# A change to a kernel

A Trainium2 kernel in raw Bass. Each change is traced through the code before it is run; then its result is given, and at the end why.

## The inputs

The reference program's inputs, by name, type and shape:

~~~text
L0_attn_x: float32 [8, 1024, 256]
L0_attn_W_dt: float32 [256, 256]
L0_attn_b_dt: float32 [256]
L0_attn_W_B: float32 [8, 256]
L0_attn_W_C: float32 [8, 256]
L0_attn_A_log: float32 [256, 8]
L0_attn_D_param: float32 [256]
L0_ffn_gate_w: float32 [15, 256]
L0_ffn_fc1_w: float32 [15, 512, 256]
L0_ffn_fc1_b: float32 [15, 512]
L0_ffn_geglu_mult: float32 [15, 256]
L0_ffn_fc2_w: float32 [15, 256, 256]
L0_ffn_fc2_b: float32 [15, 256]
L0_ffn_s_fc1_w: float32 [1024, 256]
L0_ffn_s_fc1_b: float32 [1024]
L0_ffn_s_geglu_mult: float32 [512]
L0_ffn_s_fc2_w: float32 [256, 512]
L0_ffn_s_fc2_b: float32 [256]
~~~

## The kernel

This version passes the check below. Parts that the changes do not touch are left out, as marked.

~~~python
from contextlib import ExitStack
import concourse.bass as bass
from concourse import mybir
F32 = mybir.dt.float32
I32 = mybir.dt.int32
U32 = mybir.dt.uint32
BF16 = mybir.dt.bfloat16
ALU = mybir.AluOpType
ACT = mybir.ActivationFunctionType
AX = mybir.AxisListType
ds = bass.ds
P = 128
EPS = 1e-5
DT_MID, DT_HALF = (0.1 + 0.001) / 2.0, (0.1 - 0.001) / 2.0
SHARP = 0.5
# ... lines 16 to 18 left out
NORM2_SURE = 399.9
SEG = 10
# ... lines 21 to 25 left out
def model_kernel(nc, x, W_dt_t, b_dt, W_bc_t, A_log, D_param, gate_t, fc1_t, fc1_b, mult_t, fc2_t,
                 fc2_b, s_fc1_t, s_fc1_b, s_mult, s_fc2_t, s_fc2_b, out):
    NB, T, D = x.shape
    N = A_log.shape[1]
# ... lines 30 to 33 left out
    KD = D // P
# ... lines 35 to 39 left out
    NORMS = -(-T // SEG)
    GT = 4
# ... lines 42 to 49 left out
    KEEP, EARLY = 4, 13
# ... lines 51 to 55 left out
    with ExitStack() as ctx:
        def sb(name, shape, dt=F32):
            return ctx.enter_context(nc.sbuf_tensor(name, shape, dt))
        phase_sems = []
        phase_no = [0]
        def sem(name):
            phase_sems.append(nc.alloc_semaphore(f"{name}_of{phase_no[0]}"))
            return phase_sems[-1]
# ... lines 64 to 67 left out
        def wait(eng, signal, count):
            if not isinstance(count, int) or count > 0:
                eng.wait_ge(signal, count)
# ... lines 71 to 93 left out
        bank = ctx.enter_context(nc.psum_tensor("bank", [P, 8, 512], F32))
# ... lines 95 to 102 left out
        ones = sb("ones", [P, P])
# ... lines 104 to 106 left out
        out_of_bounds = sb("out_of_bounds", [P, 1], I32)
        KS = FS // P
        GN = CH = GT * P
        LOGITS_AT = KD * E * 2 * F
        all_logits = arena_dt[:, LOGITS_AT:LOGITS_AT + TILES * (E + 1)].rearrange("p (i e) -> p i e", e=E + 1)
        with ExitStack() as part:
            def sb(name, shape, dt=F32):
                return part.enter_context(nc.sbuf_tensor(name, shape, dt))
# ... lines 115 to 117 left out
            in_bounds = sb("in_bounds", [P, NORMS])
            tanh_bias = sb("tanh_bias", [P, 1])
            dt_mid = sb("dt_mid", [P, 1])
            def first_stage(order, held):
# ... lines 122 to 127 left out
                def sb(name, shape, dt=F32):
                    return weights_part.enter_context(nc.sbuf_tensor(f"{name}_in{held}", shape, dt))
# ... lines 130 to 135 left out
                def sb(name, shape, dt=F32):
                    return load_part.enter_context(nc.sbuf_tensor(f"{name}_in{held}", shape, dt))
# ... lines 138 to 143 left out
                rstd = [sb(f"rstd{s}", [P, GT]) for s in range(2)]
                minus_mean = [sb(f"minus_mean{s}", [P, GT]) for s in range(2)]
                off = [sb(f"off{s}", [P, GT]) for s in range(2)]
# ... lines 147 to 150 left out
                mean_turned, off_made = sem("mean_turned"), sem("off_made")
# ... lines 152 to 161 left out
                with nc.Block() as block:
# ... lines 163 to 203 left out
                    def _(pool):
                        pool.memset(ident[:], 0.0).then_inc(c_made, 1)
                        pool.memset(ones[:], 1.0).then_inc(c_made, 1)
# ... lines 207 to 216 left out
                        def rstds(g, s):
# ... lines 218 to 220 left out
                            pool.tensor_scalar(rstd[s][:], meanvar[s][:, :, 1], EPS, None, ALU.add).then_inc(eps_added, 1)
# ... lines 222 to 228 left out
                            pool.tensor_tensor(off[s][:], minus_mean[s][:], rstd[s][:], ALU.mult).then_inc(off_made, 1)
                        def add_skip(g, c):
                            pool.wait_ge(dx_made, g + 1)
                            pool.tensor_tensor(xin[c][:], xin[c][:], dx[c % 2][:], ALU.add).then_inc(skip_made, 1)
                        def add_log(j, s):
# ... lines 234 to 237 left out
                            pool.tensor_tensor(dt_j, dt_j, mag[s][:], ALU.add).then_inc(sp_made, 1)
# ... lines 239 to 253 left out
                    def _(dve):
                        def measure(g, c):
# ... lines 256 to 262 left out
                            wait(dve, off_made, g - 1)
# ... lines 264 to 307 left out
                    def _(pe):
                        pe.wait_ge(c_made, 10)
                        pe.wait_ge(c_loaded, 80)
                        def turn(g, s):
                            pe.wait_ge(xn_made, g + 1)
                            wait(pe, xT_written, g)
                            for k in range(KD):
                                for i in range(GT):
                                    last = pe.transpose(bank[:, 5 + k, i:GT * P:GT], xn[s][:, i, k * P:(k + 1) * P],
                                                        ident[:])
                            last.then_inc(xn_turned, 1)
# ... lines 319 to 338 left out
                        def step(it, c, g):
                            s = c % 2
                            turn(g, s)
# ... lines 342 to 351 left out
                    def _(act):
                        act.wait_ge(c_loaded, 80)
                        act.activation(a_neg[:], a_neg[:], ACT.Tanh, scale=SHARP / (A_HALF + 1e-8)).then_inc(c_a, 1)
                        act.wait_ge(c_a, 1)
                        act.activation(a_neg[:], a_neg[:], ACT.Exp, scale=A_HALF / SHARP).then_inc(c_a, 1)
# ... lines 357 to 360 left out
                        def normalise(g, c):
                            s = c % 2
                            act.wait_ge(x_loaded[c], (g - c) * 4 + 16)
                            act.wait_ge(off_made, g + 1)
                            wait(act, xn_turned, g - 1)
                            wait(act, dx_made, g - 1)
                            for i in range(GT):
                                last = act.activation(xn[s][:, i, :], xin[c][:, i, :], ACT.Identity, bias=off[s][:, i:i + 1],
                                                      scale=rstd[s][:, i:i + 1])
                            last.then_inc(xn_made, 1)
# ... lines 371 to 375 left out
                        def logs(j, s):
# ... lines 377 to 383 left out
                            for e in range(KD):
                                last = act.activation(mag[s][:, e, :], bank[:, 2 * s + e, :], ACT.Abs, bias=bdt[:, e:e + 1])
                            last.then_inc(mag_made, 1)
                            act.wait_ge(mag_made, j + 1)
                            act.activation(mag[s][:], mag[s][:], ACT.Exp, scale=-1.0).then_inc(e_made, 1)
                            act.wait_ge(e_made, j + 1)
                            act.activation(mag[s][:], mag[s][:], ACT.Ln, bias=one_col[:, 0:1]).then_inc(l_made, 1)
                        normalise(0, 0)
                        def step(it, c, g):
                            if g + 1 < GROUPS:
                                normalise(g + 1, (g + 1) % 4)
# ... lines 395 to 405 left out
            held = KEEP * T
            gT4 = arena_x[:, 0:KD * held].rearrange("p (k b t) -> p k b t", k=KD, b=KEEP)
            dtT4 = arena_dt[:, 0:KD * held].rearrange("p (k b t) -> p k b t", k=KD, b=KEEP)
            fast_part = ExitStack()
            def sb(name, shape, dt=F32):
                return fast_part.enter_context(nc.sbuf_tensor(name, shape, dt))
            TB = T // P
            TH = T // 2
            STATES = 3
# ... lines 415 to 426 stand in the diff
            meanvar = [sb(f"meanvar2_{s}", [P, GT, 2]) for s in range(2)]
            rstd = [sb(f"rstd2_{s}", [P, GT]) for s in range(2)]
            minus_mean = sb("minus_mean2", [P, GT])
            off = [sb(f"off2_{s}", [P, GT]) for s in range(2)]
            free_x, free_dt = [KD * held], [KD * held]
# ... lines 432 to 436 left out
            tanh_z = in_arena(arena_x, free_x, KD * T).rearrange("p (k t) -> p k t", k=KD)
            xnT = [in_arena(arena_x, free_x, KD * GN).rearrange("p (k t) -> p k t", k=KD) for _ in range(2)]
            xn2 = [in_arena(arena_x, free_x, GT * D).rearrange("p (i d) -> p i d", i=GT) for _ in range(2)]
            y_acc.append(in_arena(arena_dt, free_dt, TB * D).rearrange("p (t d) -> p t d", t=TB))
            sw1 = in_arena(arena_dt, free_dt, KD * 2 * FS).rearrange("p (k f) -> p k f", k=KD)
            HIDS = 3
            hid = [in_arena(arena_dt, free_dt, 2 * GN).rearrange("p (h t) -> p h t", h=2) for _ in range(HIDS)]
            assert free_dt[0] <= LOGITS_AT
            def decay(k):
                return bank[:, 2 * k:2 * k + 2, :].rearrange("p b t -> p (b t)")
            TURN, FC, SHARED = 4, 6, 7
# ... lines 448 to 461 stand in the diff
            s_loaded, pads_made = sem("s_loaded"), sem("pads_made")
            st_made, ag_made, ep_made, mean_turned, rs_made, off_made = [sem(n) for n in (
                "st_made", "ag_made", "ep_made", "mean_turned", "rs_made", "off_made")]
            xn2_made, xn2_turned, xnT_made, logits_done, logits_kept = [sem(n) for n in (
                "xn2_made", "xn2_turned", "xnT_made", "logits_done", "logits_kept")]
            gate_done, x_done, gate_kept, x_kept = [sem(n) for n in ("gate_done", "x_done", "gate_kept", "x_kept")]
            xn2_stored, hid_stored = sems("xn2_stored"), sems("hid_stored", HIDS)
            UNITS = NB * N
            EARLY_SLOTS = EARLY * KS
            MEASURED, ROOTED, NORMALISED, TURNED, COPIED, FIRST_SLOT = 10, 12, 11, 11, 12, 12
            def group_at(j, after):
                g = (j - after) // KS
                return [g] if (j - after) % KS == 0 and 0 <= g < EARLY else []
            def slot_at(j):
                q = j - FIRST_SLOT
                return [q] if 0 <= q < EARLY_SLOTS else []
            with nc.Block() as block:
                @block.scalar
                def _(act):
                    act.preload_act_table_set("exp_and_others")
                    def clamp_dt(b):
# ... lines 483 to 485 left out
                        act.activation(dt_b, dt_b, ACT.Tanh, bias=tanh_bias[:, 0:1],
                                       scale=SHARP / (DT_HALF + 1e-8)).then_inc(dt_tanh, 1)
                    def make_dt(b):
                        act.wait_ge(dt_tanh, b + 1)
                        dt_b = dtT4[:, :, b % KEEP, :]
                        act.activation(dt_b, dt_b, ACT.Identity, bias=dt_mid[:, 0:1],
                                       scale=DT_HALF / SHARP).then_inc(dt_made, 1)
                    def tanhs(j):
# ... lines 494 to 497 left out
                        for k in range(KD):
                            last = act.activation(tanh_z[:, k, :], dtT4[:, k, b % KEEP, :], ACT.Tanh, scale=a_neg[:, k, n:n + 1])
                        last.then_inc(tanh_made, 1)
                    def exps(j, k):
                        act.wait_ge(tanh_made, j + 1)
                        wait(act, scanned, 2 * (j - 1) + k + 1)
                        act.activation(decay(k), tanh_z[:, k, :], ACT.Exp, scale=DA_HALF / SHARP).then_inc(decay_made, 1)
                    def scale_y(j):
                        b, n = j // N, j % N
                        act.wait_ge(turned, BY_PE * j + ON_ACT + 1)
                        wait(act, y_pooled, j - 1)
                        for i, t in enumerate(STEPS[ON_ACT]):
                            last = act.activation(scaled[j % 2][:, i * D:(i + 1) * D],
# ... lines 511 to 527 stand in the diff
                        act.activation(hid[q % HIDS][:, 0, :], bank[:, FC, :], ACT.Copy).then_inc(gate_kept, 1)
                    def keep_x(q):
                        i = q % KS
# ... lines 531 to 536 stand in the diff
                            wait(act, x_done, KS * (g - 1))
                            wait(act, logits_done, g - 1)
                        act.activation(xnT[g % 2][:, k, :], bank[:, SHARED, :], ACT.Copy).then_inc(xnT_made, 1)
                    clamp_dt(0)
                    make_dt(0)
                    tanhs(0)
                    exps(0, 0)
                    exps(0, 1)
                    for j in range(UNITS):
                        b, n = j // N, j % N
                        for q in slot_at(j - 2):
# ... lines 548 to 553 stand in the diff
                        for q in slot_at(j - 1):
# ... lines 555 to 565 stand in the diff
                            make_dt(b + 1)
                    for q in slot_at(UNITS - 2):
                        keep_x(q)
                    for q in slot_at(UNITS - 1):
                        keep_gate(q)
                    scale_y(UNITS - 1)
                    for q in slot_at(UNITS - 1):
                        keep_x(q)
                @block.gpsimd
                def _(pool):
                    pool.memset(all_logits, -3.0e38).then_inc(pads_made, 1)
                    def times_dt(b, k):
# ... lines 578 to 589 stand in the diff
                        wait(pool, xn2_made, g - 1)
                        pool.tensor_scalar(rstd[c][:], meanvar[c][:, :, 1], EPS, None, ALU.add).then_inc(ep_made, 1)
                        pool.wait_ge(ep_made, g + 1)
                        pool.tensor_scalar(minus_mean[:], meanvar[c][:, :, 0], -1.0, None, ALU.mult).then_inc(mean_turned, 1)
                        pool.tensor_tensor(rstd[c][:], rstd[c][:], minus_half[:].to_broadcast([P, GT]), ALU.pow)\
                            .then_inc(rs_made, 1)
# ... lines 596 to 609 stand in the diff
                            pool.wait_ge(acc_loaded[b % ACCS], 16 * (b // ACCS + 1))
                        pool.wait_ge(y_scaled, j + 1)
                        wait(pool, y_pooled, j)
                        onto = y_acc[b % ACCS][:, 6:8, :]
                        pool.tensor_tensor(onto, onto, scaled[j % 2][:].rearrange("p (t d) -> p t d", t=2), ALU.add)\
                            .then_inc(y_pooled, 1)
                    times_dt(0, 1)
                    for j in range(UNITS):
                        b, n = j // N, j % N
                        for hf in range(2):
# ... lines 620 to 644 stand in the diff
                    def turn(j, q):
                        pe.wait_ge(scanned, 2 * (j + 1))
                        if q == 1:
                            wait(pe, y_scaled, j)
                        else:
                            wait(pe, y_added, ON_DVE * j + q - (1 if q > 1 else 0))
                        for i, t in enumerate(STEPS[q]):
                            for k in range(KD):
                                last = pe.transpose(
# ... lines 654 to 667 stand in the diff
                            pe.wait_ge(xnT_made, KD * (g + 1))
                            wait(pe, x_kept, q)
                        else:
                            pe.wait_ge(gate_kept, q + 1)
                        for k in range(KD):
                            last = pe.matmul(bank[:, FC, :], sw1[:, k, (FS, 0)[h] + i * P:(FS, 0)[h] + (i + 1) * P],
# ... lines 674 to 680 stand in the diff
                                                 sgate[:, k, :], start=(k == 0), stop=(k == KD - 1))
                        last.then_inc(logits_done, 1)
                    def turn_xn2(g, k):
# ... lines 684 to 721 stand in the diff
                        dve.wait_ge(decay_made, 2 * j + k + 1)
                        dve.wait_ge(u_made, 2 * (j + 1))
                        h = state[j % STATES][:, k, :]
                        dve.tensor_tensor_scan(h, decay(k), h, 0.0, ALU.mult, ALU.add).then_inc(scanned, 1)
                    def add_y(j, q):
                        b, n = j // N, j % N
                        if n == 0 and q == 0:
                            dve.wait_ge(acc_loaded[b % ACCS], 16 * (b // ACCS + 1))
                        dve.wait_ge(turned, BY_PE * j + q + 1)
                        wait(dve, y_added, ON_DVE * (j - 1) + q + 1)
                        for i, t in enumerate(STEPS[q]):
                            last = dve.scalar_tensor_tensor(
                                y_acc[b % ACCS][:, t, :], bank[:, TURN + (BY_PE * j + q) % 2, i * D:(i + 1) * D],
                                c_tok[:, b * TB + t, n:n + 1], y_acc[b % ACCS][:, t, :], ALU.mult, ALU.add)
                        last.then_inc(y_added, 1)
                    def measure(g):
                        b = g // 2
                        dve.wait_ge(y_added, ON_DVE * N * (b + 1))
                        dve.wait_ge(y_pooled, N * (b + 1))
                        for i in range(GT):
                            dve.bn_stats(stats[:, i, :], y_acc[b % ACCS][:, g % 2 * GT + i, :]).then_inc(st_made, 1)
                        dve.wait_ge(st_made, GT * (g + 1))
                        wait(dve, off_made, g - 1)
# ... lines 745 to 747 left out
                    def keep_logits(g):
                        dve.wait_ge(logits_done, g + 1)
                        dve.wait_ge(pads_made, 1)
                        dve.tensor_copy(all_logits[:, g * GT:(g + 1) * GT, 0:E],
                                        bank[:, SHARED, 0:GT * (E + 1)].rearrange("p (i e) -> p i e", e=E + 1)[:, :, 0:E])\
                           .then_inc(logits_kept, 1)
# ... lines 754 to 780 stand in the diff
                    def rows_of(t, b):
                        return t[b * T:(b + 1) * T, :].rearrange("(h p i) d -> p h i d", p=P, i=GT)
                    def halves(buf):
                        return buf[:].rearrange("p (h i) d -> p h i d", i=GT)
                    def load(b):
                        c = b % ACCS
                        wait(sp, acc_stored[c], 16 * (b // ACCS))
                        if b >= ACCS:
                            sp.wait_ge(xn2_made, 2 * (b - ACCS + 1))
                        sp.dma_start(halves(y_acc[c]), rows_of(x_skip, b)).then_inc(acc_loaded[c], 16)
                    def store(b):
                        sp.wait_ge(y_added, (b + 1) * (N * ON_DVE))
                        sp.wait_ge(y_pooled, N * (b + 1))
                        sp.dma_start(rows_of(x_mid, b), halves(y_acc[b % ACCS])).then_inc(acc_stored[b % ACCS], 16)
                    def load_b(j):
                        b, n = j // N, j % N
                        wait(sp, u_made, 2 * (j - BUFS + 1))
                        sp.dma_start(b_all[j % BUFS][:], bc_rows[n, b * T:(b + 1) * T].partition_broadcast(P))\
                          .then_inc(b_loaded[j % BUFS], 16)
                    def load_batch(b):
                        c = b % KEEP
                        sp.wait_ge(scanned, 2 * N * (b - KEEP + 1))
                        wait(sp, batch_loaded[b % 2], 32 * ((b - KEEP) // 2))
                        sp.dma_start(gT4[:, :, c, :], x_parked[:, :, c * T:(c + 1) * T]).then_inc(batch_loaded[b % 2], 16)
                        sp.dma_start(dtT4[:, :, c, :], dt_parked[:, :, c * T:(c + 1) * T]).then_inc(batch_loaded[b % 2], 16)
                    def store_xn2(g):
                        sp.wait_ge(xn2_made, g + 1)
                        sp.dma_start(group_rows(x_norm, g), xn2[g % 2]).then_inc(xn2_stored[g % 2], 16)
# ... lines 809 to 817 left out
                    sp.dma_start(sgate[:], gate_t.rearrange("(k p) e -> p k e", p=P)).then_inc(s_loaded, 16)
                    sp.dma_start(sw1, s_fc1_t.rearrange("(k p) f -> p k f", p=P)).then_inc(s_loaded, 16)
                    with nc.allow_non_contiguous_dma(reason="small constants, once"):
                        sp.dma_start(sbx[:], s_fc1_b.rearrange("(k p) -> p k", p=P)).then_inc(s_loaded, 16)
                    LATER = 5
                    for j in range(BUFS, UNITS + FIRST_SLOT + 2 + LATER + KS):
                        if j < UNITS:
                            load_b(j)
                        if j % N == 1 + LATER and N < j <= N * NB + 1 + LATER:
                            store(j // N - 1)
                        if j % N == LATER and j > N and j // N - 1 + KEEP < NB:
                            load_batch(j // N - 1 + KEEP)
                        if j >= 2 * N and (j - 2 * N) % N == LATER and j // N - 2 + ACCS < NB:
                            load(j // N - 2 + ACCS)
                        for g in group_at(j - LATER, NORMALISED + 1):
# ... lines 833 to 835 left out
                    for c in range(ACCS):
                        sp.wait_ge(acc_stored[c], 16 * len(range(c, NB, ACCS)))
                    for c in range(2):
                        sp.wait_ge(xn2_stored[c], 16 * len(range(c, EARLY, 2)))
# ... lines 840 to 843 left out
            rescaled = nc.values_load(out_of_bounds[0:1, 0:1], min_val=0, max_val=1)
            with nc.If(rescaled > 0):
                nc.all_engine_barrier()
                first_stage(list(range(GROUPS)), NB)
                gT = arena_x[:, :].rearrange("p (k b t) -> p k b t", k=KD, b=NB)
                dtT4 = arena_dt[:, :].rearrange("p (k b t) -> p k b t", k=KD, b=NB)
                whole_tanh, whole_dt, whole_g = sem("whole_tanh"), sem("whole_dt"), sem("whole_g")
                with nc.Block() as block:
                    @block.scalar
                    def _(act):
                        act.preload_act_table_set("exp_and_others")
                        for b in range(NB):
                            dt_b = dtT4[:, :, b, :]
                            act.activation(dt_b, dt_b, ACT.Tanh, bias=tanh_bias[:, 0:1],
                                           scale=SHARP / (DT_HALF + 1e-8)).then_inc(whole_tanh, 1)
                            act.wait_ge(whole_tanh, b + 1)
                            act.activation(dt_b, dt_b, ACT.Identity, bias=dt_mid[:, 0:1],
                                           scale=DT_HALF / SHARP).then_inc(whole_dt, 1)
                    @block.vector
                    def _(dve):
                        for b in range(NB):
                            dve.wait_ge(whole_dt, b + 1)
                            dve.tensor_tensor(gT[:, :, b, :], gT[:, :, b, :], dtT4[:, :, b, :], ALU.mult).then_inc(whole_g, 1)
                        dve.wait_ge(whole_g, NB)
                end_phase()
                scan_part = ExitStack()
                def sb(name, shape, dt=F32):
                    return scan_part.enter_context(nc.sbuf_tensor(name, shape, dt))
                W = R * NB
                dA = [sb(f"dA{s}", [P, W * SEG]) for s in range(2)]
                u = sb("u", [P, W * SEG])
                h = sb("h", [P, W * SEG])
                hc = sb("hc", [P, W * SEG])
                t1 = sb("t1", [P, W])
                h0 = sb("h0", [P, W])
                sq = sb("sq", [P, W])
                h_last = sb("h_last", [P, W])
                norm2 = sb("norm2", [P, NB])
                norm = sb("norm", [P, NB])
                scale = sb("scale", [P, NB])
                z_made, tanh_z, dA_made, scanned = sems("z_made"), sems("tanh_z"), sems("dA_made"), sems("scanned")
                b_spread, c_spread, u_made, hc_made = sem("b_spread"), sem("c_spread"), sem("u_made"), sem("hc_made")
                decayed, h0_made, sq_made, sq_summed = sem("decayed"), sem("h0_made"), sem("sq_made"), sem("sq_summed")
# ... lines 887 to 892 left out
                bcv = bc_all[:, :].rearrange("r (b t) -> r b t", b=NB)
# ... lines 894 to 901 left out
                with nc.Block() as block:
# ... lines 903 to 913 left out
                    def _(pool):
                        def body(it, s, seg, L):
                            wait(pool, scanned[s], it)
# ... lines 917 to 923 left out
                            pool.tensor_tensor(norm[:], norm2[:], half[:, 0:NB], ALU.pow).then_inc(norm_made, 1)
                        segments(pool, body)
                    @block.scalar
                    def _(act):
                        act.preload_act_table_set("exp_and_others")
                        def body(it, s, seg, L):
# ... lines 930 to 933 left out
                            act.activation(z, z, ACT.Exp, scale=DA_HALF / SHARP).then_inc(dA_made[s], 1)
                        segments(act, body)
                    @block.tensor
                    def _(pe):
                        def body(it, s, seg, L):
# ... lines 939 to 954 left out
                            pe.wait_ge(sq_made, seg + 1)
                            wait(pe, norm2_made, seg)
                            pe.matmul(bank[:, 4, 0:W], ones[:], sq[:], start=True, stop=True).then_inc(sq_summed, 1)
# ... lines 958 to 961 left out
                    def _(dve):
# ... lines 963 to 966 left out
                        def body(it, s, seg, L):
# ... lines 968 to 984 left out
                            dve.tensor_tensor(grid(t1), grid(h_last), d3[:, :, :, 0], ALU.mult).then_inc(decayed, 1)
                            dve.wait_ge(decayed, seg + 1)
                            dve.wait_ge(u_made, seg + 1)
                            dve.tensor_tensor(grid(h0), grid(t1), u3[:, :, :, 0], ALU.add).then_inc(h0_made, 1)
                            dve.memset(d3[:, :, :, 0], 0.0).then_inc(dA_cut, 1)
                            dve.wait_ge(h0_made, seg + 1)
                            dve.tensor_tensor(sq[:], h0[:], h0[:], ALU.mult).then_inc(sq_made, 1)
                            dve.wait_ge(sq_summed, seg + 1)
                            dve.tensor_reduce(norm2[:], bank[:, 4, 0:W].rearrange("p (r b) -> p b r", r=R), AX.X,
                                              ALU.add).then_inc(norm2_made, 1)
                            dve.wait_ge(norm_made, seg + 1)
                            dve.tensor_scalar(norm[:], norm[:], 1e-8, None, ALU.add).then_inc(eps_in, 1)
                            dve.wait_ge(eps_in, seg + 1)
                            dve.reciprocal(scale[:], norm[:]).then_inc(inv_made, 1)
                            dve.wait_ge(inv_made, seg + 1)
                            dve.tensor_scalar(scale[:], scale[:], NORM_MAX, 1.0, ALU.mult, ALU.min).then_inc(scale_made, 1)
                            dve.wait_ge(scale_made, seg + 1)
                            dve.tensor_tensor(u3[:, :, :, 0], grid(h0), scale[:].unsqueeze(1).to_broadcast([P, R, NB]),
                                              ALU.mult).then_inc(h0_in, 1)
# ... lines 1004 to 1027 left out
                def sb(name, shape, dt=F32):
                    return turn_part.enter_context(nc.sbuf_tensor(name, shape, dt))
# ... lines 1030 to 1070 left out
                def sb(name, shape, dt=F32):
                    return early_part.enter_context(nc.sbuf_tensor(name, shape, dt))
                sgate, sw1 = sb("egate", [P, KD, E]), sb("ew1", [P, KD, 2 * FS])
                sbx = sb("esbx", [P, 2 * KS])
                x2, xn2, xnT = sb("ex2", [P, GT, D]), sb("exn2", [P, GT, D]), sb("exnT", [P, KD, GN])
                hid = sb("ehid", [P, 2, GN])
                stats, meanvar, rstd = sb("estats", [P, GT, 6]), sb("emeanvar", [P, GT, 2]), sb("erstd", [P, GT])
                minus_mean, off = sb("eminus_mean", [P, GT]), sb("eoff", [P, GT])
                s_loaded, pads_made, x2_loaded, xn2_stored, hid_stored = [sem(n) for n in (
                    "es_loaded", "epads", "ex2_loaded", "exn2_stored", "ehid_stored")]
                st_made, ag_made, ep_made, mean_turned, rs_made, off_made, xn2_made, xn2_turned, xnT_made = [sem(n) for n in (
                    "est", "eag", "eep", "emean", "ers", "eoff", "exn2", "exn2_turned", "exnT")]
                logits_done, logits_kept, gate_done, x_done, gate_kept, x_kept = [sem(n) for n in (
                    "elogits", "elogits_kept", "egate_done", "ex_done", "egate_kept", "ex_kept")]
                with nc.Block() as block:
# ... lines 1086 to 1138 left out
                    def _(act):
                        for g in range(EARLY):
# ... lines 1141 to 1143 left out
                            for i in range(GT):
                                last = act.activation(xn2[:, i, :], x2[:, i, :], ACT.Identity, bias=off[:, i:i + 1],
                                                      scale=rstd[:, i:i + 1])
# ... lines 1147 to 1186 left out
        with ExitStack() as part:
            def sb(name, shape, dt=F32):
                return part.enter_context(nc.sbuf_tensor(name, shape, dt))
# ... lines 1190 to 1197 left out
            def sb(name, shape, dt=F32):
                return route_part.enter_context(nc.sbuf_tensor(name, shape, dt))
# ... lines 1200 to 1204 left out
            xn2 = arena_x[:, late + 2 * GD:late + 3 * GD].rearrange("p (i d) -> p i d", i=GT)
# ... lines 1206 to 1208 left out
            HIDS = 4
# ... lines 1210 to 1215 left out
            rstd = sb("rstdb", [P, GT])
            minus_mean = sb("minus_meanb", [P, GT])
            off = sb("offb", [P, GT])
# ... lines 1219 to 1247 left out
            HK, COLS = GK // 2, E * RING_COLS
# ... lines 1249 to 1292 left out
            x2_loaded, xn2_stored, xm_loaded, stored = sem("x2_loaded"), sem("xn2_stored"), sems("xm_loaded"), sems("sh_stored")
            hid_loaded, late_stored = sems("hid_loaded", HIDS), sems("late_stored")
            gate_loaded, s_loaded, w2_loaded, w_loaded, s_scaled, w_scaled = [sem(n) for n in (
                "gate_loaded", "s_loaded", "w2_loaded", "w_loaded", "s_scaled", "w_scaled")]
            st_made, ag_made, ep_made, mean_turned, rs_made, off_made, xn2_made, xn2_turned, xnT_made = [sem(n) for n in (
                "st_made", "ag_made", "ep_made", "mean_turned", "rs_made", "off_made", "xn2_made", "xn2_turned",
                "xnT_made")]
            logits_done, logits_kept, best_made, at_made, index_made = [sem(n) for n in (
# ... lines 1301 to 1329 left out
            with nc.Block() as block:
# ... lines 1331 to 1440 left out
                def _(pe):
                    def turn(n):
                        pe.wait_ge(xn2_made, n + 1)
                        wait(pe, xnT_made, n)
                        for k in range(KD):
                            for i in range(GT):
                                last = pe.transpose(bank[:, 4 + k, i * P:(i + 1) * P], xn2[:, i, k * P:(k + 1) * P], ident[:])
                        last.then_inc(xn2_turned, 1)
# ... lines 1449 to 1534 left out
                def _(act):
# ... lines 1536 to 1538 left out
                    def normalise(n):
                        act.wait_ge(off_made, n + 1)
                        wait(act, xn2_turned, n)
                        wait(act, xn2_stored, 16 * n)
                        for i in range(GT):
                            last = act.activation(xn2[:, i, :], x2[n % 2][:, i, :], ACT.Identity,
                                                  bias=off[:, i:i + 1], scale=rstd[:, i:i + 1])
                        last.then_inc(xn2_made, 1)
                    def copy_xnT(n):
                        act.wait_ge(xn2_turned, n + 1)
                        wait(act, logits_done, n)
                        wait(act, x_done, KS * n)
                        act.activation(xnT[:], bank[:, 4:6, :], ACT.Copy).then_inc(xnT_made, 1)
# ... lines 1552 to 1566 left out
                    def one_hot(g, h):
# ... lines 1568 to 1571 left out
                        for m in range(HK):
                            last = act.activation(slot_hot[h][:, m, :], number[:, 0:P], ACT.Abs, scale=-1.0,
                                                  bias=slot_block[g % 4][:, 0, h * HK + m:h * HK + m + 1])
                        last.then_inc(distances, 1)
                        act.wait_ge(distances, 2 * g + h + 1)
                        for m in range(HK):
                            at = h * HK + m
                            last = act.activation(slot_hot[h][:, m, :], slot_hot[h][:, m, :], ACT.Relu,
                                                  scale=minus_no[g % 4][:, at:at + 1], bias=choice_no[g % 4][:, at:at + 1])
                        last.then_inc(slots_hot, 1)
                    def gelu(q):
                        i = q % KS
                        act.wait_ge(hid_loaded[q % HIDS], 16 * (q // HIDS + 1))
                        act.activation(hid[q % HIDS][:, 0, :], hid[q % HIDS][:, 0, :], ACT.Gelu,
                                       bias=sb1[:, KS + i:KS + i + 1]).then_inc(gelu_made, 1)
# ... lines 1587 to 1641 left out
                def _(dve):
# ... lines 1643 to 1651 left out
                    def keep_logits(n):
                        dve.wait_ge(logits_done, n + 1)
                        g = EARLY + n
                        dve.tensor_copy(all_logits[:, g * GT:(g + 1) * GT, 0:E],
                                        bank[:, 3, 0:GT * (E + 1)].rearrange("p (i e) -> p i e", e=E + 1)[:, :, 0:E])\
                           .then_inc(logits_kept, 1)
# ... lines 1658 to 1666 left out
                    def choose(g):
# ... lines 1668 to 1688 left out
                        for i in range(GT):
                            wait(dve, seen_made, GT * g + i)
                            onto = seen[s][:, i + 1, :] if i + 1 < GT else seen[1 - s][:, 0, :]
# ... lines 1692 to 1838 left out
            def sb(name, shape, dt=F32):
                return exp_part.enter_context(nc.sbuf_tensor(name, shape, dt))
# ... lines 1841 to 2093 left out
~~~

## The check

Each version is built for the chip and then run in the instruction-level simulator with its race detector on. The run must end, and the outputs must be finite and agree with the reference within bounds. A version can fail by a data race, a semaphore race, a deadlock, NaN or inf, wrong values, a read of memory that it has not written, or a refusal by the build. The simulator fills memory that was never written with NaN and refuses most reads of bytes that still belong to an earlier tile.

## Change 1, to the kernel above

~~~diff
--- before.py
+++ after.py
@@ -415,12 +415,11 @@
             state = [sb(f"state{s}", [P, KD, T]) for s in range(STATES)]
             BUFS = 3
             b_all = [sb(f"b_all{s}", [P, T]) for s in range(BUFS)]
-            sq = [sb(f"state_sq{s}", [P, KD, NORMS]) for s in range(2)]
-            sq_one = [sb(f"sq_one{s}", [P, KD, NORMS]) for s in range(2)]
             ACCS = 3
             scaled = [sb(f"scaled{s}", [P, 2 * D]) for s in range(2)]
             y_acc = [sb(f"y_acc{s}", [P, TB, D]) for s in range(2)]
-            all_in = sb("all_in", [P, 1])
+            all_in, row_out = sb("all_in", [P, 1]), sb("row_out", [P, 1])
+            rows_checked, rows_counted = sem("rows_checked"), sem("rows_counted")
             sgate = sb("sgate", [P, KD, E])
             sbx = sb("sbx", [P, 2 * KS])
             stats = sb("stats2", [P, GT, 6])
@@ -448,14 +447,14 @@
             STEPS = ((0, 1), (2, 3), (4, 5), (6, 7))
             ON_DVE, ON_ACT = 3, 3
             BY_PE = len(STEPS)
-            norms_in_psum = bank[:, SHARED, 64:64 + NORMS]
+            gram_in_psum = bank[0:NORMS, SHARED, 64:64 + NORMS]
             tanh_made, decay_made, u_made = sem("z_tanh"), sem("decay_made"), sem("u_made")
             b_loaded = sems("b_loaded", BUFS)
-            scanned, turned, y_added, sq_made, sq_summed = (
-                sem("scanned"), sem("turned"), sem("y_added"), sem("sq_made"), sem("sq_summed"))
-            sq_taken = sem("sq_taken")
+            scanned, turned, y_added, gram_done = sem("scanned"), sem("turned"), sem("y_added"), sem("gram_done")
             y_scaled, y_pooled = sem("y_scaled"), sem("y_pooled")
-            norms_checked, bounds_clear, checked = sem("norms_checked"), sem("bounds_clear"), sem("checked")
+            gram_added, batch_checked, bounds_clear, checked = (
+                sem("gram_added"), sem("batch_checked"), sem("bounds_clear"), sem("checked"))
+            gram_sum = [sb(f"gram_sum{s}", [NORMS, NORMS]) for s in range(2)]
             acc_loaded, acc_stored = sems("acc_loaded", ACCS), sems("acc_stored", ACCS)
             dt_tanh, dt_made, g_made = sem("dt_tanh"), sem("dt_made"), sem("g_made")
             batch_loaded = sems("batch_loaded", 2)
@@ -511,17 +510,6 @@
                                                   bank[:, TURN + (BY_PE * j + ON_ACT) % 2, i * D:(i + 1) * D], ACT.Copy,
                                                   scale=c_tok[:, b * TB + t, n:n + 1])
                         last.then_inc(y_scaled, 1)
-                    def square(j):
-                        b, n = j // N, j % N
-                        act.wait_ge(scanned, 2 * (j + 1))
-                        if n == 0:
-                            wait(act, sq_summed, b - 1)
-                            onto = sq[b % 2]
-                        else:
-                            before_last = (j - 2) // N * (N - 1) + (j - 2) % N
-                            wait(act, sq_made, before_last)
-                            onto = sq_one[j % 2]
-                        act.activation(onto[:], state[j % STATES][:, :, 0:T:SEG], ACT.Square).then_inc(sq_taken, 1)
                     def keep_gate(q):
                         act.wait_ge(gate_done, q + 1)
                         wait(act, hid_stored[q % HIDS], 16 * (q // HIDS))
@@ -531,6 +519,14 @@
                         act.wait_ge(x_done, q + 1)
                         act.activation(hid[q % HIDS][:, 1, :], bank[:, FC, :], ACT.Identity, bias=sbx[:, i:i + 1])\
                            .then_inc(x_kept, 1)
+                    def normalise(g):
+                        act.wait_ge(off_made, g + 1)
+                        wait(act, xn2_turned, KD * (g - 1))
+                        wait(act, xn2_stored[g % 2], 16 * (g // 2))
+                        for i in range(GT):
+                            last = act.activation(xn2[g % 2][:, i, :], y_acc[g // 2 % ACCS][:, g % 2 * GT + i, :],
+                                                  ACT.Identity, bias=off[g % 2][:, i:i + 1], scale=rstd[g % 2][:, i:i + 1])
+                        last.then_inc(xn2_made, 1)
                     def copy_xnT(g, k):
                         act.wait_ge(xn2_turned, KD * g + k + 1)
                         if k == 0:
@@ -548,6 +544,9 @@
                             keep_x(q)
                         if j + 1 < UNITS:
                             tanhs(j + 1)
+                        for g in group_at(j, NORMALISED + 1):
+                            normalise(g)
+                        if j + 1 < UNITS:
                             exps(j + 1, 0)
                         for g in group_at(j, COPIED):
                             copy_xnT(g, 0)
@@ -555,11 +554,10 @@
                             keep_gate(q)
                         if j > 0:
                             scale_y(j - 1)
+                        for g in group_at(j, COPIED):
+                            copy_xnT(g, 1)
                         if j + 1 < UNITS:
                             exps(j + 1, 1)
-                        square(j)
-                        for g in group_at(j, COPIED):
-                            copy_xnT(g, 1)
                         if n == 3 and b + 1 < NB:
                             clamp_dt(b + 1)
                         if n == 4 and b + 1 < NB:
@@ -578,12 +576,6 @@
                         pool.wait_ge(dt_made, b + 1)
                         g_b = gT4[:, k, b % KEEP, :]
                         pool.tensor_tensor(g_b, g_b, dtT4[:, k, b % KEEP, :], ALU.mult).then_inc(g_made, 1)
-                    def add_square(j):
-                        b, n = j // N, j % N
-                        pool.wait_ge(sq_taken, j + 1)
-                        if n > 0:
-                            wait(pool, sq_made, b * (N - 1) + n - 1)
-                            pool.tensor_tensor(sq[b % 2][:], sq[b % 2][:], sq_one[j % 2][:], ALU.add).then_inc(sq_made, 1)
                     def rstds(g):
                         c = g % 2
                         pool.wait_ge(ag_made, g + 1)
@@ -596,14 +588,6 @@
                         pool.wait_ge(mean_turned, g + 1)
                         pool.wait_ge(rs_made, g + 1)
                         pool.tensor_tensor(off[c][:], minus_mean[:], rstd[c][:], ALU.mult).then_inc(off_made, 1)
-                    def normalise(g):
-                        pool.wait_ge(off_made, g + 1)
-                        wait(pool, xn2_turned, KD * (g - 1))
-                        wait(pool, xn2_stored[g % 2], 16 * (g // 2))
-                        for i in range(GT):
-                            last = pool.tensor_scalar(xn2[g % 2][:, i, :], y_acc[g // 2 % ACCS][:, g % 2 * GT + i, :],
-                                                      rstd[g % 2][:, i:i + 1], off[g % 2][:, i:i + 1], ALU.mult, ALU.add)
-                        last.then_inc(xn2_made, 1)
                     def add_scaled(j):
                         b, n = j // N, j % N
                         if n == 0:
@@ -620,25 +604,20 @@
                             here = slice(hf * TH, (hf + 1) * TH)
                             pool.wait_ge(b_loaded[j % BUFS], 16 * (j // BUFS + 1))
                             wait(pool, turned, BY_PE * (j - STATES) + (2 if hf == 0 else BY_PE))
-                            wait(pool, sq_taken, j - STATES + 1)
+                            wait(pool, gram_done, j - STATES + 1)
                             if n == 0 and hf == 0:
                                 pool.wait_ge(g_made, KD * (b + 1))
                             pool.tensor_tensor(
                                 state[j % STATES][:, :, here], gT4[:, :, b % KEEP, here],
                                 b_all[j % BUFS][:, here].unsqueeze(1).to_broadcast([P, KD, TH]), ALU.mult).then_inc(u_made, 1)
-                        if j > 1:
-                            add_square(j - 2)
                         if n in (6, 7) and b + 1 < NB:
                             times_dt(b + 1, n - 6)
                         if j > 2:
                             add_scaled(j - 3)
                         for g in group_at(j, ROOTED):
                             rstds(g)
-                            normalise(g)
                     add_scaled(UNITS - 3)
-                    add_square(UNITS - 2)
                     add_scaled(UNITS - 2)
-                    add_square(UNITS - 1)
                     add_scaled(UNITS - 1)
                 @block.tensor
                 def _(pe):
@@ -654,14 +633,14 @@
                                     bank[:, TURN + (BY_PE * j + q) % 2, i * D + k * P:i * D + (k + 1) * P],
                                     state[j % STATES][:, k, t // GT * CH + t % GT:(t // GT + 1) * CH:GT], ident[:])
                         last.then_inc(turned, 1)
-                    def add_squares(b):
-                        pe.wait_ge(sq_made, (N - 1) * (b + 1))
-                        wait(pe, norms_checked, b)
-                        wait(pe, xnT_made, KD * min(EARLY, 2 * b))
-                        wait(pe, logits_kept, min(EARLY, 2 * b - 1))
+                    def gram(j):
+                        wait(pe, gram_added, j)
+                        wait(pe, xnT_made, KD * min(EARLY, (j - 1 - TURNED) // KS + 1))
+                        wait(pe, logits_kept, min(EARLY, (j - 2 - FIRST_SLOT) // KS + 1))
                         for k in range(KD):
-                            last = pe.matmul(norms_in_psum, ones[:], sq[b % 2][:, k, :], start=(k == 0), stop=(k == KD - 1))
-                        last.then_inc(sq_summed, 1)
+                            h = state[j % STATES][:, k, 0:T:SEG]
+                            last = pe.matmul(gram_in_psum, h, h, start=(k == 0), stop=(k == KD - 1))
+                        last.then_inc(gram_done, 1)
                     def fc1(q, h):
                         g, i = q // KS, q % KS
                         if h == 0:
@@ -674,7 +653,7 @@
                                              xnT[g % 2][:, k, :], start=(k == 0), stop=(k == KD - 1))
                         last.then_inc((gate_done, x_done)[h], 1)
                     def logits(g):
-                        wait(pe, norms_checked, (KS * g + FIRST_SLOT + 1) // N)
+                        wait(pe, gram_added, KS * g + FIRST_SLOT + 2)
                         for i in range(GT):
                             for k in range(KD):
                                 last = pe.matmul(bank[:, SHARED, i * (E + 1):i * (E + 1) + E], xnT[g % 2][:, k, i * P:(i + 1) * P],
@@ -684,38 +663,53 @@
                         pe.wait_ge(xn2_made, g + 1)
                         wait(pe, xnT_made, KD * g + k)
                         wait(pe, logits_kept, g)
-                        wait(pe, norms_checked, (KS * g + TURNED) // N)
+                        wait(pe, gram_added, KS * g + TURNED + 1)
                         for i in range(GT):
                             last = pe.transpose(bank[:, SHARED, i * P:(i + 1) * P], xn2[g % 2][:, i, k * P:(k + 1) * P], ident[:])
                         last.then_inc(xn2_turned, 1)
-                    pe.wait_ge(s_loaded, 48)
                     for j in range(UNITS):
                         turn(j, 0)
                         turn(j, 1)
-                        if j > 0 and j % N == 0:
-                            add_squares(j // N - 1)
                         for q in slot_at(j):
+                            if q == 0:
+                                pe.wait_ge(s_loaded, 48)
                             fc1(q, 0)
+                        turn(j, 2)
+                        gram(j)
+                        turn(j, 3)
                         for g in group_at(j, TURNED):
                             turn_xn2(g, 0)
-                        turn(j, 2)
-                        turn(j, 3)
-                        for g in group_at(j, TURNED):
-                            turn_xn2(g, 1)
                         for q in slot_at(j):
                             fc1(q, 1)
                             if q % KS == 1:
                                 logits(q // KS)
-                    add_squares(NB - 1)
+                        for g in group_at(j, TURNED):
+                            turn_xn2(g, 1)
+                    pe.wait_ge(rows_checked, 1)
+                    pe.wait_ge(logits_kept, EARLY)
+                    pe.matmul(bank[:, SHARED, 0:1], ones[:], row_out[:], start=True, stop=True).then_inc(rows_counted, 1)
                 @block.vector
                 def _(dve):
                     dve.memset(in_bounds[:], 1.0).then_inc(bounds_clear, 1)
                     dve.wait_ge(bounds_clear, 1)
                     def check(b):
-                        dve.wait_ge(sq_summed, b + 1)
-                        dve.scalar_tensor_tensor(in_bounds[:], norms_in_psum, NORM2_SURE,
-                                                 in_bounds[:], ALU.is_le, ALU.min).then_inc(norms_checked, 1)
-                        dve.wait_ge(norms_checked, b + 1)
+                        dve.wait_ge(gram_added, N * (b + 1))
+                        wait(dve, batch_checked, b)
+                        dve.scalar_tensor_tensor(in_bounds[0:NORMS, :], gram_sum[b % 2][:], NORM2_SURE, in_bounds[0:NORMS, :],
+                                                 ALU.is_le, ALU.min).then_inc(batch_checked, 1)
+                    def add_gram(j):
+                        if j % N == 0:
+                            if j > 0:
+                                check(j // N - 1)
+                            wait(dve, batch_checked, j // N - 1)
+                            dve.wait_ge(gram_done, j + 1)
+                            dve.tensor_copy(gram_sum[j // N % 2][:], gram_in_psum).then_inc(gram_added, 1)
+                        else:
+                            dve.wait_ge(gram_done, j + 1)
+                            dve.wait_ge(gram_added, j)
+                            total = gram_sum[j // N % 2][:]
+                            dve.scalar_tensor_tensor(total, gram_in_psum, 1.0, total, ALU.mult, ALU.add)\
+                               .then_inc(gram_added, 1)
                     dve.wait_ge(dt_made, 1)
                     dve.tensor_tensor(gT4[:, 0, 0, :], gT4[:, 0, 0, :], dtT4[:, 0, 0, :], ALU.mult).then_inc(g_made, 1)
                     def scan(j, k):
@@ -754,27 +748,30 @@
                     for j in range(UNITS):
                         b, n = j // N, j % N
                         scan(j, 0)
+                        for g in group_at(j, FIRST_SLOT + 3):
+                            keep_logits(g)
                         if j > 0:
                             add_y(j - 1, 0)
                             add_y(j - 1, 1)
                         scan(j, 1)
                         if j > 0:
                             add_y(j - 1, 2)
-                        if n == 1 and b > 0:
-                            check(b - 1)
+                            add_gram(j - 1)
                         for g in group_at(j, MEASURED):
                             measure(g)
-                        for g in group_at(j, FIRST_SLOT + 3):
-                            keep_logits(g)
                     for q in range(ON_DVE):
                         add_y(UNITS - 1, q)
                     for g in range(EARLY):
                         if KS * g + FIRST_SLOT + 3 >= UNITS:
                             keep_logits(g)
+                    add_gram(UNITS - 1)
                     check(NB - 1)
+                    dve.wait_ge(batch_checked, NB)
                     dve.tensor_reduce(all_in[:], in_bounds[:], AX.X, ALU.min).then_inc(checked, 1)
                     dve.wait_ge(checked, 1)
-                    dve.tensor_scalar(out_of_bounds[:], all_in[:], 0.5, None, ALU.is_lt).then_inc(checked, 1)
+                    dve.tensor_scalar(row_out[:], all_in[:], 0.5, None, ALU.is_lt).then_inc(rows_checked, 1)
+                    dve.wait_ge(rows_counted, 1)
+                    dve.tensor_scalar(out_of_bounds[:], bank[:, SHARED, 0:1], 0.5, None, ALU.is_gt).then_inc(checked, 1)
                     dve.wait_ge(checked, 2)
                 @block.sync
                 def _(sp):
~~~

### Trace

1. Hunks, in order.
 - Buffers: `sq` and `sq_one` go; `row_out`, `rows_checked`, `rows_counted` come.
 - PSUM view: `norms_in_psum` becomes `gram_in_psum = bank[0:NORMS, SHARED, 64:64+NORMS]` in bank 7. `gram_done`, `gram_added`, `batch_checked` and two `gram_sum` are added.
 - Scalar: `square` goes; `normalise` arrives between `tanhs(j + 1)` and `exps(j + 1, 0)`; `copy_xnT(g, 1)` precedes `exps(j + 1, 1)`.
 - Pool: `add_square` and `normalise` go; `sq_taken` becomes `gram_done`.
 - PE: `gram(j)` runs every unit; the waits on bank 7 change; `s_loaded` moves to q == 0; `turn_xn2` moves; a final ones matmul is added.
 - Vector: `add_gram`, new `check`, `keep_logits` moved after `scan(j, 0)`, new tail.

2. Constants. `STEPS` has 8 blocks, so T = 1024 and NORMS = ceil(1024/10) = 103. The old pair `(j...)//N` against `2 * b` groups, with `n in (6, 7)` and `MEASURED = 10`, fits N = 8, KS = 4, KD = 2. NB = 8 gives UNITS = 64, and the hand run uses these values.

3. Operands. `h = state[...][:, k, 0:T:SEG]` is [128, 103] for each k, so the matmul gives [103, 103], 412 bytes within the 2 KiB bank, columns 64 to 166. `start` on k = 0 clears bits on all four quadrants, since 103 rounds up to 128. Both k write the same columns. `scalar_tensor_tensor(total, gram_in_psum, 1.0, total, ...)` has one PSUM input, which the Trainium skill's "PSUM — Partial Sum Buffer" permits. Everything starts at partition 0.

4. Do the values still decide the same flag? The diagonal, summed over n, is the old squared norm. An off-diagonal entry is bounded by the larger diagonal by Cauchy-Schwarz, so comparing all with 399.9 adds no false alarm beyond rounding. Rows 103 to 127 of `in_bounds` stay 1.0 from the memset. `row_out` is 1 for a bad row, and the ones matmul spreads the count to all partitions, including partition 0, which `values_load` reads. The decision is preserved.

5. Same-engine hazards on Vector. `add_gram(0)` copies after `gram_done >= 1`. `add_gram(1)` waits `gram_added >= 1` before reading `total`. `add_gram(8)` runs `check(0)`, which waits `gram_added >= 8`, then copies into `gram_sum[1]`. `add_gram(16)` runs `check(1)` and waits `batch_checked >= 1`, so `gram_sum[0]` is no longer read. The tail waits `batch_checked >= 8` before the reduce, and `checked >= 1` before `row_out`.

6. Bank 7, group 0. Unit 11: `gram(11)` then `turn_xn2(0, 0)`, which waits `gram_added >= 12`; that is `add_gram(11)`, so Vector has left the bank. `gram(12)` waits `xnT_made >= 2*((12-12)//4+1) = 2`, both Scalar copies. Unit 13: `logits(0)` waits `gram_added >= 14`. `gram(14)` waits `logits_kept >= (14-14)//4+1 = 1`. Unit 15: `turn_xn2(1, 0)` waits `logits_kept >= 1` and `gram_added >= 16`. At the end, `gram(62)` asks min(13, 13) = 13. Every change of owner is ordered.

7. Does a wait on the same unit's gram hang? `add_gram(11)` sits in Vector trip 12, after `scan(12, 1)` and `add_y(11, 2)`. The scan needs `exps(12, 1)`, which is in Scalar trip 11, and pool's u(12), which needs `gram_done >= 10` and turns of unit 9. `add_y(11, 2)` needs turned 47, already issued in unit 11. The chain does not pass through the blocked PE instruction.

8. Scalar's `normalise(0)` is in trip 12, while PE waits for it in unit 11. Reaching trip 12 needs `scale_y(10)` and `exps(12, 1)`, which need `scan(11, 1)`: all available. `off_made >= 1` comes from pool trip 12, which needs `add_scaled(9)` (from `scale_y(9)`, Scalar trip 10) and `measure(0)` of Vector trip 10, itself fed by `add_scaled(7)` in pool trip 10. Then `copy_xnT(0, 0)` follows `turn_xn2(0, 0)`.

9. Middle trip, g = 3, PE unit 23. The order is `turn_xn2(3, 0)`, `fc1(11, 1)`, `turn_xn2(3, 1)`. `fc1(11, 1)` waits `gate_kept >= 12`. Scalar trip 24 does `copy_xnT(3, 0)`, `keep_gate(11)`, `scale_y(23)`, `copy_xnT(3, 1)`, matching the PE order. `scale_y(23)` needs turned 96, from `turn(23, 3)` before `turn_xn2`. No cycle appears.

10. Unit 24: `fc1(12, 0)` waits `xnT_made >= 8` and `x_kept >= 12`. `keep_x(11)` begins Scalar trip 25, reached after `exps(25, 1)`, which asks only `scan(24, 1)`. Unit 26: `turn(26, 2)` waits `add_y(26, 0)` in Vector trip 27, behind the moved `keep_logits(3)`; `logits(3)` was unit 25, so that is met.

11. Removed waits. Pool formerly waited on `off_made` inside `normalise`. Can `rstds(g)` now overwrite `minus_mean` under the previous `off` multiply? Before `rstds(1)` in trip 16, pool's `add_scaled(13)` waits `y_scaled >= 14`, issued in Scalar trip 14, after Scalar passed `off_made >= 1` in trip 12. It is ordered transitively. `rstd[c]` and `off[c]` are guarded by `wait(pool, xn2_made, g - 1)`, now signalled by Scalar's last read.

12. Pool overwrites `state[j % 3]` after `gram_done >= j - 2`, so gram j-3 has read it; the `turned` wait covers the transposes. `y_acc` reload waits `xn2_made`, also moved with the reader. `xn2` reuse keeps both its waits. Activation Identity with [P, 1] scale and bias is the form the first stage uses.

13. `s_loaded`: sw1 is first used by `fc1(0, 0)`, just after the moved wait, and `sgate` later; `sbx` is read after `x_done`. Store and hidden-store lines 833 to 835 and the waits in `tanhs` and `clamp_dt` are left out.

14. Tail. The final matmul writes column 0 of bank 7 after `rows_checked >= 1` (all gram reads finished) and `logits_kept >= 13`. Vector reads it after `rows_counted`. Scalar's copies precede the logits. SBUF shrinks by 4 × 824 bytes and grows by 828; semaphores grow by one.

15. Weighing. No step ended in a fault. The riskiest access is gram in shared bank 7 beside transposes and logits; `wait(pe, gram_added, KS * g + TURNED + 1)`, the `gram_added` wait in `logits` and the waits in `gram` close it. The remaining doubt is in unseen waits. The forecast is a pass.

Verdict before the run: it passes the check (chance of passing: 86 in 100).

### Result

The version passed the check. It also gave the right result on a Trainium2 chip.

## Why change 1 passed

A near version failed with a data race:

~~~text
RaceCondition: Single-core race (core 0)
WRITE(gram_sum) without proper synchronization with prior op READ(gram_sum) which is DVE instruction #277, but this WRITE is only synchronized with DVE instructions through #271.
Prior Instruction I-6493 : DVE TensorScalarPtr wait:S[gram_added_of1]>=8 out=[dt.float32@in_bounds_set:[[103, 103], [1, 103]]] in=[dt.float32@gram_sum_set:[[103, 103], [1, 103]], 399.9, dt.float32@in_bounds_set:[[103, 103], [1, 103]]] op0=AluOpType.is_le reverse0=False op1=AluOpType.min reverse1=False apply_transpose=False is_tensor_scalar_addr=False is_scalar_tensor_tensor=True is_tensor_tensor_scan=False negate_second_output=False  update:S[batch_checked_of1]++1
[cut]
~~~

From that version to this one (the hunks that bear on the fault; 7 others are left out):

~~~diff
--- before.py
+++ after.py
@@ -454,5 +455,5 @@
             gram_added, batch_checked, bounds_clear, checked = (
                 sem("gram_added"), sem("batch_checked"), sem("bounds_clear"), sem("checked"))
-            gram_sum = sb("gram_sum", [NORMS, NORMS])
+            gram_sum = [sb(f"gram_sum{s}", [NORMS, NORMS]) for s in range(2)]
             acc_loaded, acc_stored = sems("acc_loaded", ACCS), sems("acc_stored", ACCS)
             dt_tanh, dt_made, g_made = sem("dt_tanh"), sem("dt_made"), sem("g_made")
@@ -690,5 +696,5 @@
                         dve.wait_ge(gram_added, N * (b + 1))
                         wait(dve, batch_checked, b)
-                        dve.scalar_tensor_tensor(in_bounds[0:NORMS, :], gram_sum[:], NORM2_SURE, in_bounds[0:NORMS, :],
+                        dve.scalar_tensor_tensor(in_bounds[0:NORMS, :], gram_sum[b % 2][:], NORM2_SURE, in_bounds[0:NORMS, :],
                                                  ALU.is_le, ALU.min).then_inc(batch_checked, 1)
                     def add_gram(j):
@@ -696,10 +702,12 @@
                             if j > 0:
                                 check(j // N - 1)
+                            wait(dve, batch_checked, j // N - 1)
                             dve.wait_ge(gram_done, j + 1)
-                            dve.tensor_copy(gram_sum[:], gram_in_psum).then_inc(gram_added, 1)
+                            dve.tensor_copy(gram_sum[j // N % 2][:], gram_in_psum).then_inc(gram_added, 1)
                         else:
                             dve.wait_ge(gram_done, j + 1)
                             dve.wait_ge(gram_added, j)
-                            dve.scalar_tensor_tensor(gram_sum[:], gram_in_psum, 1.0, gram_sum[:], ALU.mult, ALU.add)\
+                            total = gram_sum[j // N % 2][:]
+                            dve.scalar_tensor_tensor(total, gram_in_psum, 1.0, total, ALU.mult, ALU.add)\
                                .then_inc(gram_added, 1)
                     dve.wait_ge(dt_made, 1)
~~~

The place most easily broken is the reuse of `gram_sum` when a new batch begins. `add_gram(8)` first runs `check(0)`, which reads the sum of batch 0, and then starts batch 1 with a `tensor_copy`. Both are Vector instructions, and the copy does not depend on the check's result.

The near version had one `gram_sum`, and the copy waited only on `gram_done`. Its message names the prior read: the `is_le`/`min` instruction with `wait:S[gram_added_of1]>=8` that updates `batch_checked_of1`, which is `check(0)`. The later write is likely the `tensor_copy` of `add_gram(8)`, synchronised only through Vector instruction #271 while the read is #277.

Here `gram_sum[j // N % 2]` sends that copy to buffer 1. At j = 16 the copy returns to buffer 0, last read by `check(0)`, and `wait(dve, batch_checked, j // N - 1)` demands 1. `check(1)` already asks the same through `wait(dve, batch_checked, b)`. So two buffers make a completed older check sufficient.

The rule, that queue order on Vector does not order this write after the earlier read, comes from the message. The Trainium skill's "VectorE: DVE Perf Modes" measures only a same-engine read after write.

The trace in hindsight. The forecast was right. Step 5 decided it: it traced `gram_sum[1]` at j = 8 and `batch_checked >= 1` at j = 16. Step 15 ranked shared bank 7 as riskiest, while the near version broke at `gram_sum`.

Step 8 is false in "`scale_y(10)` and `exps(12, 1)`, which need `scan(11, 1)`": only the latter waits `scanned >= 24`; `scale_y(10)` waits `turned >= 44`. Step 10 is false in "asks only `scan(24, 1)`": `exps(25, 1)` also waits `tanh_made >= 26`.

Step 2 guessed N, KS and NB; the message's `>=8` and 103 support N and NORMS. Step 13 names left-out store and Scalar waits; the pass settles those doubts for the tested run.

To carry over. When a Vector accumulator is restarted by an overwrite just after another Vector instruction reads it, check that a semaphore wait covers that read, or that the overwrite goes to a second buffer whose last read is already waited for.
